# A change to a kernel

A Trainium2 kernel in raw Bass. Each change is traced through the code before it is run; then its result is given, and at the end why.

## The inputs

From the reference program:

~~~python
kernel_name = 'mk_adaln_d1_jaxref_r8_e789e4'
~~~

The reference program's inputs, by name, type and shape:

~~~text
L0_attn_hidden_states: float32 [8, 256, 256]
L0_attn_c_attn_w: float32 [256, 768]
L0_attn_c_attn_b: float32 [768]
L0_attn_c_proj_w: float32 [256, 256]
L0_attn_c_proj_b: float32 [256]
L0_attn_cam_gate: float32 [128]
L0_attn_cam_w0: float32 [1]
L0_attn_cam_w1: float32 [1]
L0_ffn_gate_weight: float32 [8, 256]
L0_ffn_gate_w: float32 [8, 176, 256]
L0_ffn_up_w: float32 [8, 176, 256]
L0_ffn_down_w: float32 [8, 256, 176]
L0_ffn_sh_gate_w: float32 [352, 256]
L0_ffn_sh_up_w: float32 [352, 256]
L0_ffn_sh_down_w: float32 [256, 352]
L0_c: float32 [8, 256]
L0_wmod: float32 [256, 1536]
~~~

## The kernel

This version passes the check below. Parts that the changes do not touch are left out, as marked.

~~~python
from contextlib import ExitStack
import numpy as np
import concourse.bass as bass
from concourse import mybir
ALU = mybir.AluOpType
ACT = mybir.ActivationFunctionType
F32 = mybir.dt.float32
F32R = mybir.dt.float32r
BF16 = mybir.dt.bfloat16
U32 = mybir.dt.uint32
I32 = mybir.dt.int32
AX = mybir.AxisListType
ds = bass.ds
P = 128
EPS = 1e-5
GUARD = 0.25
HEAD_DIM = 16
SCALE = float(HEAD_DIM) ** -0.5
LAYER_DEPTH = 0.5
META = 4
SKIP = 1 << 20
def adaln_block(nc, x_in, w_qkv, b_cols, w_proj, b_proj, gate_col, cam_w0, cam_w1,
                router_t, gu_t, down_t, sh_gu_t, sh_down_t, c_t, w_mod, out):
    B, S, D = x_in.shape
    NE = router_t.shape[1]
    F = down_t.shape[1]
    FS = sh_down_t.shape[0]
    KD = D // P
    TT = S // P
    T = B * S
    NPAIR = B // 2
    NT = (2 * T + NE * (P - 1)) // P
    REGION = T + P
    ROW = D + META
    FH = F // 2
    FT = [(f, min(P, FS - f)) for f in range(0, FS, P)]
    UNR = 3
    assert D == KD * P == 256 and S == TT * P == 256 and NT % UNR == 0 and F <= 256
    with ExitStack() as ctx:
        def sb(name, shape, dt=F32):
            return ctx.enter_context(nc.sbuf_tensor(name, shape, dt))
        def hilo(name, shape):
            return sb(name + "_hi", shape, F32R), sb(name + "_lo", shape, F32R)
        def sem(name):
            return ctx.enter_context(nc.semaphore(name))
# ... lines 46 to 100 left out
        s_h2_ready = sem("h2_ready")
        s_h2t_done = sem("h2t_done")
        s_h2_hi = sem("h2_hi")
        s_h2_lo = sem("h2_lo")
        s_lg_done = sem("lg_done")
        s_max2 = sem("max2")
        s_max1 = sem("max1")
# ... lines 108 to 131 left out
        s_h2_chain = sem("h2_chain")
        s_lg_copied = sem("lg_copied")
        s_rstd1 = sem("rstd1")
        s_rstd2 = sem("rstd2")
# ... lines 136 to 199 left out
        modrow = nc.dram_tensor("modrow", (B, 5 * D), F32, kind="Internal").ap()
        x1_dram = nc.dram_tensor("x1_dram", (B, S, D), F32, kind="Internal").ap()
        routed_in = nc.dram_tensor("routed_in", (NE * REGION, ROW), F32, kind="Internal").ap()
        routed_out = nc.dram_tensor("routed_out", (2 * T, D), F32, kind="Internal").ap()
        ident = sb("ident", [P, P])
        before = sb("before", [P, P], BF16)
# ... lines 206 to 213 left out
        lw = sb("lw", [P, 4])
        wrt = hilo("wrt", [P, KD, NE])
        wsgu = hilo("wsgu", [P, KD, 2 * FS])
        wsd = hilo("wsd", [P, len(FT), D])
        h2T = hilo("h2T", [P, KD, T])
        sacol = sb("sacol", [P, 2 * KD, B])
        h2all = sb("h2all", [P, B * TT, ROW])
        lgall = sb("lgall", [P, T])
        eps_t = sb("eps_t", [P, 2 * TT])
        minus_half = sb("minus_half", [P, 2 * TT])
# ... lines 224 to 227 left out
        def hilo_attention(name, shape):
            return tuple(attention_weights.enter_context(nc.sbuf_tensor(name + x, shape, F32R)) for x in ("_hi", "_lo"))
        wqkv = hilo_attention("wqkv", [P, KD, 3 * D])
        wproj = hilo_attention("wproj", [P, KD, D])
        psum = [ctx.enter_context(nc.psum_tensor(f"bank{i}", [P, 512], F32)) for i in range(8)]
        def parts(t, *idx):
            return t[0][idx], t[1][idx]
        def mm3(pe, out_ap, l, r, start, stop):
            pe.matmul(out_ap, l[1], r[0], start=start, stop=False)
            pe.matmul(out_ap, l[0], r[1], start=False, stop=False)
            return pe.matmul(out_ap, l[0], r[0], start=False, stop=stop)
        with ExitStack() as early:
            def tb(name, shape, dt=F32):
                return early.enter_context(nc.sbuf_tensor(name, shape, dt))
# ... lines 242 to 254 left out
            def staged(name):
                return stage[:, spans[name][0]:spans[name][1]]
            with nc.Block() as block:
# ... lines 258 to 298 left out
                def _(act):
# ... lines 300 to 312 left out
                    act.activation(wqkv[0][:, :, D:3 * D], q3[:, :, D:3 * D], ACT.Copy).then_inc(s_whi, 1)
                    for src, name, dst in ((s_wproj_in, "proj", wproj), (s_wrt_in, "rt", wrt), (s_wsgu_in, "sgu", wsgu)):
                        act.wait_ge(src, 16)
                        act.activation(dst[0][:], staged(name).rearrange("p (k n) -> p k n", k=KD),
# ... lines 317 to 322 left out
                def _(dve):
# ... lines 324 to 375 left out
                    dve.tensor_scalar(sacol[:, KD:2 * KD, :], mt[:, KD:2 * KD, :], 1.0, None, ALU.add).then_inc(s_sacol_ready, 1)
                    for n, (name, dst) in enumerate((("proj", wproj), ("rt", wrt), ("sgu", wsgu))):
                        dve.wait_ge(s_whi, 3 + n)
                        dve.tensor_tensor(dst[1][:], staged(name).rearrange("p (k n) -> p k n", k=KD),
# ... lines 380 to 405 left out
        with ExitStack() as attention:
            def tb(name, shape, dt=F32):
                return attention.enter_context(nc.sbuf_tensor(name, shape, dt))
            def two(name, shape, dt=F32):
                return [tb(f"{name}{u}", shape, dt) for u in range(2)]
            def two_hilo(name, shape):
                return [(tb(f"{name}{u}_hi", shape, F32R), tb(f"{name}{u}_lo", shape, F32R)) for u in range(2)]
# ... lines 413 to 417 left out
            QT = two_hilo("QT", [P, KD, S])
            KT = two_hilo("KT", [P, KD, S])
            VV = two_hilo("VV", [P, TT, D])
# ... lines 421 to 423 left out
            PT = two_hilo("PT", [P, KD, S])
# ... lines 425 to 436 left out
            rl = two("rl", [P, 2, TT])
            Sb, TR, CO, QK = psum[0:2], psum[2:4], psum[4:6], psum[6:8]
            def bank(t, a=2):
                return t[:, :].rearrange("p (a n) -> p a n", a=a)
            wq_ = lambda k, m: parts(wqkv, slice(None), k, slice(m * P, (m + 1) * P))
            def pe_xt(pe, b, u):
                pe.wait_ge(s_xn_ready, b + 1)
                for d in range(KD):
                    for t in range(TT):
                        last = pe.transpose(TR[u][:, d * S + t * P:d * S + (t + 1) * P],
                                            xa[u][:, t, d * P:(d + 1) * P], ident[:])
                last.then_inc(s_xt_done, 1)
            def pe_qk(pe, b, u):
                pe.wait_ge(s_h_lo, b + 1)
                if u == 1:
                    pe.wait_ge(s_qk_hi, b)
                    pe.wait_ge(s_qk_lo, b)
                for half, dst in enumerate(QK):
                    for m in range(KD):
                        for k in range(KD):
                            last = mm3(pe, dst[:, m * S:(m + 1) * S], wq_(k, half * KD + m),
                                       parts(hT[u], slice(None), k), k == 0, k == KD - 1)
                    last.then_inc(s_qk_done, 1)
            def pe_v(pe, b, u):
                for t in range(TT):
                    for k in range(KD):
                        last = mm3(pe, QK[u][:, t * D:(t + 1) * D],
                                   parts(hT[u], slice(None), k, slice(t * P, (t + 1) * P)),
                                   parts(wqkv, slice(None), k, slice(2 * D, 3 * D)), k == 0, k == KD - 1)
                last.then_inc(s_v_done, 1)
            def pe_scores(pe, b, u, second):
                if second:
                    pe.wait_ge(s_qp_hi, b + 1)
                    pe.wait_ge(s_qp_lo, b + 1)
                else:
                    pe.wait_ge(s_qk_hi, b + 1)
                    pe.wait_ge(s_qk_lo, b + 1)
                ks = KD if second else 1
                for t in range(TT):
                    for k in range(ks):
                        last = mm3(pe, Sb[u][:, t * S:(t + 1) * S],
                                   parts(QT[u], slice(None), k, slice(t * P, (t + 1) * P)),
                                   parts(KT[u], slice(None), k), k == 0, k == ks - 1)
                last.then_inc(s_s2_done if second else s_s1_done, 1)
            def pe_pt(pe, b, u, second):
                pe.wait_ge(s_exp2 if second else s_norm1, b + 1)
                for k in range(TT):
                    for t in range(TT):
                        last = pe.transpose(TR[u][:, k * S + t * P:k * S + (t + 1) * P],
                                            pr[u][:, t, k * P:(k + 1) * P], ident[:])
                last.then_inc(s_pt2_done if second else s_pt1_done, 1)
            def pe_ctx(pe, b, u, second):
                if second:
                    pe.wait_ge(s_pt2_hi, b + 1)
                    pe.wait_ge(s_pt2_lo, b + 1)
                else:
                    pe.wait_ge(s_pt1_hi, b + 1)
                    pe.wait_ge(s_pt1_lo, b + 1)
                    pe.wait_ge(s_v_hi, b + 1)
                    pe.wait_ge(s_v_lo, b + 1)
                for m in range(KD if second else 1):
                    for k in range(TT):
                        last = mm3(pe, CO[u][:, m * S:(m + 1) * S],
                                   parts(VV[u], slice(None), k, slice(m * P, (m + 1) * P)),
                                   parts(PT[u], slice(None), k), k == 0, k == TT - 1)
                last.then_inc(s_c2_done if second else s_c1_done, 1)
            def pe_out(pe, b, u):
                pe.wait_ge(s_ctx_hi, b + 1)
                pe.wait_ge(s_ctx_lo, b + 1)
                for t in range(TT):
                    for m in range(KD):
                        last = mm3(pe, CO[u][:, t * D:(t + 1) * D],
                                   parts(PT[u], slice(None), m, slice(t * P, (t + 1) * P)),
                                   parts(wproj, slice(None), m), m == 0, m == KD - 1)
                last.then_inc(s_o_done, 1)
            def pe_h2t(pe, b, u):
                pe.wait_ge(s_h2_ready, b + 1)
                for d in range(KD):
                    for t in range(TT):
                        last = pe.transpose(TR[u][:, d * S + t * P:d * S + (t + 1) * P],
                                            h2[u][:, t, d * P:(d + 1) * P], ident[:])
                last.then_inc(s_h2t_done, 1)
            def pe_logits(pe, b, u):
                pe.wait_ge(s_h2_hi, b + 1)
                pe.wait_ge(s_h2_lo, b + 1)
                for k in range(KD):
                    last = mm3(pe, Sb[u][0:NE, 0:S], parts(wrt, slice(None), k),
                               parts(h2T, slice(None), k, ds(b * S, S)), k == 0, k == KD - 1)
                last.then_inc(s_lg_done, 1)
            def act_exp(act, b, u, second):
                act.wait_ge(s_max2 if second else s_max1, b + 1)
                i = int(second)
                for t in range(TT):
                    last = act.activation(pr[u][:, t, :], Sb[u][:, t * S:(t + 1) * S], ACT.Exp,
                                          bias=nm[u][:, i, t:t + 1], accum_out=ls[u][:, i, t:t + 1])
                last.then_inc(s_exp2 if second else s_exp1, 1)
            def act_norm(act, b, u):
                act.wait_ge(s_rl1, b + 1)
                for t in range(TT):
                    last = act.activation(pr[u][:, t, :], pr[u][:, t, :], ACT.Copy, scale=rl[u][:, 0, t:t + 1])
                last.then_inc(s_norm1, 1)
            def act_copy(act, ready, b, dst, src, done):
                act.wait_ge(ready, b + 1)
                act.activation(dst, src, ACT.Copy).then_inc(done, 1)
            def act_h(act, b, u):
                act.wait_ge(s_xt_done, b + 1)
                for d in range(KD):
                    last = act.activation(ht[u][:, d, :], TR[u][:, d * S:(d + 1) * S], ACT.Identity,
                                          scale=sacol[:, KD + d, ds(b, 1)], bias=sacol[:, d, ds(b, 1)])
                last.then_inc(s_ht_ready, 1)
            def act_qk(act, b, u):
                for half, dst in enumerate((QT, KT)):
                    act.wait_ge(s_qk_done, 2 * b + 1 + half)
                    for m in range(KD):
                        last = act.activation(dst[u][0][:, m, :], QK[half][:, m * S:(m + 1) * S], ACT.Identity,
                                              bias=cols[:, half * KD + m:half * KD + m + 1])
                last.then_inc(s_qk_hi, 1)
            def act_tanh(act, b, u):
                act.wait_ge(s_c1_done, b + 1)
                act.activation(th[u][:], CO[u][:, 0:S], ACT.Tanh, scale=cols[:, 3 * KD:3 * KD + 1],
                               bias=cols[:, 3 * KD + 1:3 * KD + 2]).then_inc(s_tanh_done, 1)
            def act_ctx(act, b, u):
                act.wait_ge(s_c2_done, b + 1)
                act.activation(PT[u][0][:], bank(CO[u]), ACT.Copy).then_inc(s_ctx_hi, 1)
            def dve_max(dve, b, u, second):
                dve.wait_ge(s_s2_done if second else s_s1_done, b + 1)
                dve.tensor_reduce(nm[u][:, int(second), :], bank(Sb[u]), AX.X, ALU.max,
                                  negate=True).then_inc(s_max2 if second else s_max1, 1)
            def dve_rl(dve, b, u, second):
                i = int(second)
                dve.wait_ge(s_exp2 if second else s_exp1, b + 1)
                dve.reciprocal(rl[u][:, i, :], ls[u][:, i, :]).then_inc(s_rl2 if second else s_rl1, 1)
            def dve_lo(dve, ready, b, src, hi, lo, done):
                dve.wait_ge(ready, b + 1)
                dve.tensor_tensor(lo, src, hi.bitcast(F32), ALU.subtract).then_inc(done, 1)
            def dve_h(dve, b, u):
                dve.wait_ge(s_ht_ready, b + 1)
                dve.tensor_copy(hT[u][0][:], ht[u][:]).then_inc(s_h_hi, 1)
                dve.wait_ge(s_h_hi, b + 1)
                dve.tensor_tensor(hT[u][1][:], ht[u][:], hT[u][0][:].bitcast(F32), ALU.subtract).then_inc(s_h_lo, 1)
            def biased_lo(dve, dst, src, bias, m):
                return dve.scalar_tensor_tensor(dst[1][:, m, :], src[:, m * S:(m + 1) * S], bias,
                                                dst[0][:, m, :].bitcast(F32), ALU.add, ALU.subtract)
            def dve_qk(dve, b, u):
                dve.wait_ge(s_qk_hi, b + 1)
                for half, dst in enumerate((QT, KT)):
                    for m in range(KD):
                        last = biased_lo(dve, dst[u], QK[half], cols[:, half * KD + m:half * KD + m + 1], m)
                last.then_inc(s_qk_lo, 1)
            def dve_qp(dve, b, u):
                dve.wait_ge(s_tanh_done, b + 1)
                dve.wait_ge(s_qf_ready, b + 1)
                dve.scalar_tensor_tensor(qf[u][:], th[u][:], lw[:, 3:4], qf[u][:], ALU.mult, ALU.add).then_inc(s_qp_ready, 1)
            def dve_x1(dve, b, u):
                dve.wait_ge(s_o_done, b + 1)
                dve.wait_ge(s_rl2, b + 1)
                dve.wait_ge((s_mb0_in, s_mb1_in)[u], 8 * (b - u + 2))
                for t in range(TT):
                    last = dve.scalar_tensor_tensor(yb[u][:, t, :], CO[u][:, t * D:(t + 1) * D], rl[u][:, 1, t:t + 1],
                                                    mb[u][:, 0, :], ALU.mult, ALU.mult)
                last.then_inc(s_y_ready, 1)
            def dve_stats(dve, p, src, bst, mv, spare, stats, var, ready):
                for u in range(2):
                    dve.wait_ge(*ready(u))
                    for t in range(TT):
                        last = dve.bn_stats(bst[:, u * TT + t, :], src[u][:, t, :])
                last.then_inc(stats, 1)
                dve.wait_ge(stats, 2 * p + 1)
                dve.memset(spare[:], 0.0).then_inc(stats, 1)
                for j in range(2 * TT):
                    last = dve.bn_aggr(mv[:, j, :], bst[:, j, :])
                last.then_inc(var, 1)
            def dve_ln1_stats(dve, p):
                dve_stats(dve, p, xa, bst1, mv1, spare1, s_stats1, s_var1, lambda u: ((s_xa0_in, s_xa1_in)[u], 16 * (p + 1)))
            def dve_ln2_stats(dve, p):
                dve_stats(dve, p, xr, bst2, mv2, spare2, s_stats2, s_var2, lambda u: (s_x1_ready, 2 * p + 1 + u))
            def dve_normalise(dve, p, rstd, src, dst, mv, rs, done):
                dve.wait_ge(rstd, 2 * p + 2)
                for u in range(2):
                    for t in range(TT):
                        j = u * TT + t
                        last = dve.tensor_scalar(dst[u][:, t, :], src[u][:, t, :], mv[:, j, 0:1], rs[:, j:j + 1],
                                                 ALU.subtract, ALU.mult)
                    last.then_inc(done, 1)
            def pool_xg(pool, b, u):
                pool.wait_ge((s_xr0_in, s_xr1_in)[u], 8 * (b - u + 2))
                pool.wait_ge((s_mb0_in, s_mb1_in)[u], 8 * (b - u + 2))
                pool.tensor_tensor(xr[u][:], xr[u][:], mb[u][:, 1:2, :].to_broadcast([P, TT, D]), ALU.add).then_inc(s_xg_ready, 1)
            def pool_rstd(pool, p, var, mv, rs, rstd):
                pool.wait_ge(var, p + 1)
                pool.tensor_tensor(rs[:], mv[:, :, 1], eps_t[:], ALU.add).then_inc(rstd, 1)
                pool.wait_ge(rstd, 2 * p + 1)
                pool.tensor_tensor(rs[:], rs[:], minus_half[:], ALU.pow).then_inc(rstd, 1)
            def pool_qf(pool, b, u):
                pool.wait_ge(s_qk_lo, b + 1)
                pool.tensor_tensor(qf[u][:], QT[u][0][:, 0, :].bitcast(F32), QT[u][1][:, 0, :].bitcast(F32),
                                   ALU.add).then_inc(s_qf_ready, 1)
            def pool_x1(pool, b, u):
                pool.wait_ge(s_xg_ready, b + 1)
                pool.wait_ge(s_y_ready, b + 1)
                pool.tensor_tensor(xr[u][:], xr[u][:], yb[u][:], ALU.add).then_inc(s_x1_ready, 1)
            def pool_h2(pool, b, u):
                pool.wait_ge(s_xn2_ready, b + 1)
                if not (type(b) is int and b < 2):
                    pool.wait_ge((s_h2c0, s_h2c1)[u], 8 * (b - u))
                pool.tensor_tensor(h2[u][:], yb[u][:], mb[u][:, 2:3, :].to_broadcast([P, TT, D]), ALU.mult).then_inc(s_h2_chain, 1)
                pool.wait_ge(s_h2_chain, b + 1)
                pool.tensor_tensor(h2[u][:], h2[u][:], mb[u][:, 3:4, :].to_broadcast([P, TT, D]), ALU.add).then_inc(s_h2_ready, 1)
            def pair_of(p):
                return ((2 * p, 0), (2 * p + 1, 1))
            def pe_front(pe, p):
                for b, u in pair_of(p):
                    pe_xt(pe, b, u)
                for b, u in pair_of(p):
                    pe_qk(pe, b, u)
            def pe_turn(pe, p, post, front):
                for b, u in pair_of(p):
                    pe_scores(pe, b, u, False)
                for b, u in pair_of(p):
                    pe_v(pe, b, u)
                for b, u in pair_of(p):
                    pe_pt(pe, b, u, False)
                for b, u in pair_of(p):
                    pe_ctx(pe, b, u, False)
                if front:
                    for b, u in pair_of(p + 1):
                        pe_xt(pe, b, u)
                for b, u in pair_of(p):
                    pe_scores(pe, b, u, True)
                if front:
                    pe_qk(pe, 2 * p + 2, 0)
                for b, u in pair_of(p):
                    pe_pt(pe, b, u, True)
                for b, u in pair_of(p):
                    pe_ctx(pe, b, u, True)
                if front:
                    pe_qk(pe, 2 * p + 3, 1)
                if post:
                    for b, u in pair_of(p - 1):
                        pe_h2t(pe, b, u)
                pe_out(pe, 2 * p, 0)
                if post:
                    for b, u in pair_of(p - 1):
                        pe_logits(pe, b, u)
                pe_out(pe, 2 * p + 1, 1)
                if post:
                    pe.wait_ge(s_lg_copied, 2 * p)
            def act_turn(act, p, post, front):
                for b, u in pair_of(p):
                    act_exp(act, b, u, False)
                act_norm(act, 2 * p, 0)
                act_copy(act, s_v_done, 2 * p, VV[0][0][:], bank(QK[0]), s_v_hi)
                act_norm(act, 2 * p + 1, 1)
                act_copy(act, s_pt1_done, 2 * p, PT[0][0][:], bank(TR[0]), s_pt1_hi)
                act_copy(act, s_v_done, 2 * p + 1, VV[1][0][:], bank(QK[1]), s_v_hi)
                act_copy(act, s_pt1_done, 2 * p + 1, PT[1][0][:], bank(TR[1]), s_pt1_hi)
                for b, u in pair_of(p):
                    act_tanh(act, b, u)
                for b, u in pair_of(p):
                    act_copy(act, s_qp_ready, b, QT[u][0][:, 0, :], qf[u][:], s_qp_hi)
                if front:
                    for b, u in pair_of(p + 1):
                        act_h(act, b, u)
                for b, u in pair_of(p):
                    act_exp(act, b, u, True)
                for b, u in pair_of(p):
                    act_copy(act, s_pt2_done, b, PT[u][0][:], bank(TR[u]), s_pt2_hi)
                if front:
                    act_qk(act, 2 * p + 2, 0)
                for b, u in pair_of(p):
                    act_ctx(act, b, u)
                if front:
                    act_qk(act, 2 * p + 3, 1)
                if post:
                    act_post(act, p - 1)
            def act_post(act, p):
                for b, u in pair_of(p):
                    act_copy(act, s_h2t_done, b, h2T[0][:, :, ds(b * S, S)], bank(TR[u]), s_h2_hi)
                for b, u in pair_of(p):
                    act_copy(act, s_lg_done, b, lgall[0:NE, ds(b * S, S)], Sb[u][0:NE, 0:S], s_lg_copied)
            def dve_turn(dve, p, post, front):
                for b, u in pair_of(p):
                    dve_max(dve, b, u, False)
                if front:
                    dve_ln1_stats(dve, p + 1)
                for b, u in pair_of(p):
                    dve_rl(dve, b, u, False)
                for b, u in pair_of(p):
                    dve_lo(dve, s_v_hi, b, bank(QK[u]), VV[u][0][:], VV[u][1][:], s_v_lo)
                    dve_lo(dve, s_pt1_hi, b, bank(TR[u]), PT[u][0][:], PT[u][1][:], s_pt1_lo)
                if front:
                    dve_normalise(dve, p + 1, s_rstd1, xa, xa, mv1, rs1, s_xn_ready)
                for b, u in pair_of(p):
                    dve_qp(dve, b, u)
                for b, u in pair_of(p):
                    dve_lo(dve, s_qp_hi, b, qf[u][:], QT[u][0][:, 0, :], QT[u][1][:, 0, :], s_qp_lo)
                if front:
                    dve_h(dve, 2 * p + 2, 0)
                for b, u in pair_of(p):
                    dve_max(dve, b, u, True)
                if post:
                    dve_ln2_stats(dve, p - 1)
                if front:
                    dve_h(dve, 2 * p + 3, 1)
                for b, u in pair_of(p):
                    dve_rl(dve, b, u, True)
                for b, u in pair_of(p):
                    dve_lo(dve, s_pt2_hi, b, bank(TR[u]), PT[u][0][:], PT[u][1][:], s_pt2_lo)
                if post:
                    dve_normalise(dve, p - 1, s_rstd2, xr, yb, mv2, rs2, s_xn2_ready)
                if front:
                    dve_qk(dve, 2 * p + 2, 0)
                for b, u in pair_of(p):
                    dve_lo(dve, s_ctx_hi, b, bank(CO[u]), PT[u][0][:], PT[u][1][:], s_ctx_lo)
                if front:
                    dve_qk(dve, 2 * p + 3, 1)
                if post:
                    dve_h2_lo(dve, p - 1)
                for b, u in pair_of(p):
                    dve_x1(dve, b, u)
            def dve_h2_lo(dve, p):
                for b, u in pair_of(p):
                    dve_lo(dve, s_h2_hi, b, bank(TR[u]), h2T[0][:, :, ds(b * S, S)], h2T[1][:, :, ds(b * S, S)], s_h2_lo)
            def pool_turn(pool, p, post, front):
                if front:
                    pool_rstd(pool, p + 1, s_var1, mv1, rs1, s_rstd1)
                if post:
                    pool_rstd(pool, p - 1, s_var2, mv2, rs2, s_rstd2)
                    for b, u in pair_of(p - 1):
                        pool_h2(pool, b, u)
                if front:
                    pool_qf(pool, 2 * p + 2, 0)
                    pool_qf(pool, 2 * p + 3, 1)
                for b, u in pair_of(p):
                    pool_xg(pool, b, u)
                for b, u in pair_of(p):
                    pool_x1(pool, b, u)
            def sp_front(sp, p):
                for b, u in pair_of(p):
                    if not (type(p) is int and p == 0):
                        sp.wait_ge(s_xt_done, b - 1)
                    sp.dma_start(xa[u][:], x_in[ds(b, 1)].rearrange("o (t p) d -> p (o t) d", p=P)).then_inc((s_xa0_in, s_xa1_in)[u], 16)
            def sp_mid(sp, p, first):
                for b, u in pair_of(p):
                    if not first:
                        sp.wait_ge(s_h2_ready, b - 1)
                    sp.dma_start(mb[u][:], modrow[ds(b, 1), 0:4 * D].to_broadcast([P, 4 * D]).rearrange("p (j d) -> p j d", d=D)).then_inc((s_mb0_in, s_mb1_in)[u], 16)
                    if not first:
                        sp.wait_ge((s_x1_out0, s_x1_out1)[u], 8 * (b - u))
                    sp.dma_start(xr[u][:], x_in[ds(b, 1)].rearrange("o (t p) d -> p (o t) d", p=P)).then_inc((s_xr0_in, s_xr1_in)[u], 16)
            def sp_store(sp, p):
                for b, u in pair_of(p):
                    sp.wait_ge(s_x1_ready, b + 1)
                    sp.dma_start(x1_dram[ds(b, 1)].rearrange("o (t p) d -> p (o t) d", p=P), xr[u][:]).then_inc((s_x1_out0, s_x1_out1)[u], 16)
            def sp_keep(sp, p):
                for b, u in pair_of(p):
                    sp.wait_ge(s_h2_ready, b + 1)
                    sp.dma_start(h2all[:, ds(b * TT, TT), 0:D], h2[u][:]).then_inc((s_h2c0, s_h2c1)[u], 16)
            with nc.Block() as block:
                @block.sync
                def _(sp):
                    sp_front(sp, 0)
                    sp_front(sp, 1)
                    sp_mid(sp, 0, True)
                    with sp.Fori(1, NPAIR - 1) as p:
                        sp_front(sp, p + 1)
                        sp_store(sp, p - 1)
                        sp_mid(sp, p, False)
                        sp_keep(sp, p - 1)
                    p = NPAIR - 1
                    sp_store(sp, p - 1)
                    sp_mid(sp, p, False)
                    sp_keep(sp, p - 1)
                    sp_store(sp, p)
                    sp_keep(sp, p)
                    for x in (s_x1_out0, s_x1_out1, s_h2c0, s_h2c1):
                        sp.wait_ge(x, 16 * NPAIR)
                @block.gpsimd
                def _(pool):
                    pool_rstd(pool, 0, s_var1, mv1, rs1, s_rstd1)
                    for b, u in pair_of(0):
                        pool_qf(pool, b, u)
                    pool_turn(pool, 0, False, True)
                    with pool.Fori(1, NPAIR - 1) as p:
                        pool_turn(pool, p, True, True)
                    p = NPAIR - 1
                    pool_turn(pool, p, True, False)
                    pool_rstd(pool, p, s_var2, mv2, rs2, s_rstd2)
                    for b, u in pair_of(p):
                        pool_h2(pool, b, u)
                @block.scalar
                def _(act):
                    for b, u in pair_of(0):
                        act_h(act, b, u)
                    for b, u in pair_of(0):
                        act_qk(act, b, u)
                    act_turn(act, 0, False, True)
                    with act.Fori(1, NPAIR - 1) as p:
                        act_turn(act, p, True, True)
                    act_turn(act, NPAIR - 1, True, False)
                    act_post(act, NPAIR - 1)
                @block.vector
                def _(dve):
                    dve_ln1_stats(dve, 0)
                    dve_normalise(dve, 0, s_rstd1, xa, xa, mv1, rs1, s_xn_ready)
                    for b, u in pair_of(0):
                        dve_h(dve, b, u)
                    for b, u in pair_of(0):
                        dve_qk(dve, b, u)
                    dve_turn(dve, 0, False, True)
                    with dve.Fori(1, NPAIR - 1) as p:
                        dve_turn(dve, p, True, True)
                    dve_turn(dve, NPAIR - 1, True, False)
                    p = NPAIR - 1
                    dve_ln2_stats(dve, p)
                    dve_normalise(dve, p, s_rstd2, xr, yb, mv2, rs2, s_xn2_ready)
                    dve_h2_lo(dve, p)
                @block.tensor
                def _(pe):
                    pe_front(pe, 0)
                    pe_turn(pe, 0, False, True)
                    with pe.Fori(1, NPAIR - 1) as p:
                        pe_turn(pe, p, True, True)
                    pe_turn(pe, NPAIR - 1, True, False)
                    p = NPAIR - 1
                    for b, u in pair_of(p):
                        pe_h2t(pe, b, u)
                    for b, u in pair_of(p):
                        pe_logits(pe, b, u)
        attention_weights.close()
        with ExitStack() as ffn:
            def tb(name, shape, dt=F32):
                return ffn.enter_context(nc.sbuf_tensor(name, shape, dt))
            def ring(name, n, shape, dt=F32):
                return [tb(f"{name}{r}", shape, dt) for r in range(n)]
            def ring_hilo(name, n, shape):
                return [(tb(f"{name}{r}_hi", shape, F32R), tb(f"{name}{r}_lo", shape, F32R)) for r in range(n)]
            W1 = KD * 2 * F
            wgu = (tb("wgu_hi", [P, KD, NE * 2 * F], F32R), tb("wgu_lo", [P, KD, NE * 2 * F], F32R))
            wdn = (tb("wdn_hi", [FH, 2, NE * D], F32R), tb("wdn_lo", [FH, 2, NE * D], F32R))
            wstage = ring("wstage", 2, [P, W1 + 2 * D])
            res = tb("res", [P, B, TT, D])
            gball = lgall[:].rearrange("p (b o d) -> p b o d", b=B, o=1)
            x1b = ring("x1b", 2, [P, TT, D])
            sact = ring("sact", 2, [P, S])
            aact = ring("aact", 2, [P, S])
            aT = ring_hilo("aT", 2, [P, len(FT), S])
            og = ring("og", 2, [P, TT, D])
            xt_in = ring("xt_in", 4, [P, ROW])
            eT = [tuple(h[:, 0, q * S:(q + 1) * S].rearrange("p (k n) -> p k n", k=KD) for h in h2T) for q in range(4)]
            avT = [tuple(h[0:FH, 1, q * S:(q + 1) * S].rearrange("p (k n) -> p k n", k=2) for h in h2T) for q in range(2)]
            sg = [wstage[q][:, 0:F] for q in range(2)]
            av = [wstage[q][:, F:2 * F] for q in range(2)]
            yo = [wstage[q % 2][:, 2 * F + q // 2 * D:2 * F + (q // 2 + 1) * D] for q in range(4)]
            second = ring("second", 2, [P, 1])
            wt = ring("wt", 2, [P, 1])
            dest = ring("dest", 4, [P, 1], U32)
            NR = T // P
            NG = NE // 2
            taken = [0]
            def scratch(*shape):
                n = int(np.prod(shape))
                at = B // 2 * TT * D + taken[0]
                taken[0] += n
                flat = res[:].rearrange("p b t d -> p (b t d)")[:, at:at + n]
                names = "abc"[:len(shape)]
                return flat.rearrange(f"p ({' '.join(names)}) -> p {' '.join(names)}", **dict(zip(names, shape)))
            r_sc = scratch(NR, NE)
            r_mx = scratch(NR)
            r_gm = scratch(NR, NG)
            r_gt, r_eq = (lgall[:, i * NR * NE * NE:(i + 1) * NR * NE * NE].rearrange("p (t j i) -> p t j i", j=NE, i=NE)
                          for i in range(2))
            r_grank = scratch(NR, NG)
            r_rank = scratch(NR, NE)
            r_sel = scratch(2, NR, NE)
            r_both = scratch(NR, NE // 2).bitcast(BF16)
            r_pos = scratch(NR, NE)
            r_tmp = scratch(2, NR, NE)
            r_slot = scratch(2, NR)
            slot_u = tb("slot_u", [P, 2, NR], U32)
            r_w = scratch(2, NR)
            r_at = scratch(2, NR)
            r_cnt = scratch(NE)
            r_last = scratch(NE)
            r_end = scratch(NE, T // P)
# ... lines 922 to 926 left out
            def gu_stage(r):
                return wstage[r][:, 0:W1].rearrange("p (k n) -> p k n", k=KD)
            def dn_stage(r):
                return wstage[r][0:FH, W1:].rearrange("p (j n) -> p j n", j=2)
            def bank2(t, n=256):
                return t[:, 0:2 * n].rearrange("p (a n) -> p a n", a=2)
            GUb = [psum[0:3], psum[3:6]]
            DN = psum[6:8]
            XTb, EGU, ATb, EDN = psum[0:2], psum[2:4], psum[4:6], psum[6:8]
            LOG = psum[6][:, 0:NR * NE]
            RNK = psum[7][:, 0:NR * NE]
            TOT = psum[7][:, NR * NE:(NR + 1) * NE]
            def pe_logits_t(pe):
                for j in range(NR):
                    last = pe.transpose(LOG[:, j * NE:(j + 1) * NE], lgall[0:NE, j * P:(j + 1) * P], ident[0:NE, 0:NE])
                last.then_inc(s_lt_done, 1)
            def pe_rank(pe):
                pe.wait_ge(s_both_ready, 1)
                pe.matmul(RNK, before[:], r_both.rearrange("p t e -> p (t e)"), start=True, stop=False)
                for j in range(NR - 1):
                    pe.matmul(RNK[:, (j + 1) * NE:].rearrange("p (t e) -> p t e", e=NE), ones[:],
                              r_both[:, j:j + 1, :].to_broadcast([P, NR - 1 - j, NE]), start=False, stop=(j == NR - 2))
                for j in range(NR):
                    last = pe.matmul(TOT, ones[:], r_both[:, j, :], start=(j == 0), stop=(j == NR - 1))
                last.then_inc(s_rank_done, 1)
            def dve_route_scores(dve):
                dve.wait_ge(s_lt_done, 1)
                L = LOG.rearrange("p (t e) -> p t e", e=NE)
                dve.tensor_reduce(r_mx, L, AX.X, ALU.max).then_inc(s_rt_a, 1)
                dve.wait_ge(s_rt_a, 1)
                dve.tensor_tensor(r_sc, L, r_mx.unsqueeze(2).to_broadcast([P, NR, NE]), ALU.subtract).then_inc(s_rt_a, 1)
            def act_route(act):
                act.wait_ge(s_rt_a, 2)
                act.activation(r_sc, r_sc, ACT.Exp).then_inc(s_rt_exp, 1)
            def dve_route_select(dve):
                k = [0]
                def done(ins):
                    ins.then_inc(s_rt_b, 1)
                    k[0] += 1
                    return k[0]
# ... lines 967 to 1015 left out
                def done(ins):
                    ins.then_inc(s_rt_c, 1)
                    k[0] += 1
                    return k[0]
# ... lines 1020 to 1037 left out
                def done(ins):
                    ins.then_inc(s_tab, 1)
                    k[0] += 1
                    return k[0]
# ... lines 1042 to 1078 left out
            def pool_scatter(pool):
                pool.wait_ge(s_slots_ready, 1)
                for j in range(NR):
                    for i in range(2):
                        pool.indirect_dma_start(
                            out=routed_in, out_offset=bass.IndirectOffsetOnAxis(slot_u[:, i, j:j + 1], 0),
                            in_=h2all[:, j, :], in_offset=None).then_inc(s_scattered, 16)
            def sp_weights(sp, e, r):
                if 2 <= e < 2 + NEP:
                    sp.wait_ge(s_split_pool, e - 1)
                elif e >= 2 + NEP:
                    sp.wait_ge(s_split_dve, e - 1 - NEP)
                sp.dma_start(gu_stage(r), gu_t[:, ds(e, 1), :].rearrange("(k p) o n -> p k (o n)", p=P)).then_inc((s_est0_in, s_est1_in)[r], 16)
                sp.dma_start(dn_stage(r), down_t[ds(e, 1)].rearrange("o (j p) n -> p (o j) n", p=FH)).then_inc((s_est0_in, s_est1_in)[r], 16)
            def act_weights(act, e, r):
                act.wait_ge((s_est0_in, s_est1_in)[r], 16 * (e - r) + 32)
                act.activation(wgu[0][:, :, ds(e * (2 * F), 2 * F)], gu_stage(r), ACT.Copy)
                act.activation(wdn[0][:, :, ds(e * D, D)], dn_stage(r), ACT.Copy).then_inc(s_ew_hi, 1)
            NEP = 3
            def lo_gu(eng, e, r):
                eng.wait_ge(s_ew_hi, e + 1)
                return eng.tensor_tensor(wgu[1][:, :, ds(e * (2 * F), 2 * F)], gu_stage(r),
                                         wgu[0][:, :, ds(e * (2 * F), 2 * F)].bitcast(F32), ALU.subtract)
            def lo_dn(eng, e, r):
                return eng.tensor_tensor(wdn[1][:, :, ds(e * D, D)], dn_stage(r),
                                         wdn[0][:, :, ds(e * D, D)].bitcast(F32), ALU.subtract)
            def pool_weights(pool, e, r):
                lo_gu(pool, e, r)
                lo_dn(pool, e, r).then_inc(s_split_pool, 1)
            def sp_shared(sp, b, u, first):
                if not first:
                    sp.wait_ge(s_res_ready, b - 1)
                sp.dma_start(x1b[u][:], x1_dram[ds(b, 1)].rearrange("o (t p) d -> p (o t) d", p=P)).then_inc((s_x1b0_in, s_x1b1_in)[u], 16)
            def pe_shared_up(pe, b, u, first):
                if not first:
                    pe.wait_ge(s_act_mul, len(FT) * (b - 1))
                for j, (f, m) in enumerate(FT):
                    for g in range(2):
                        for k in range(KD):
                            last = mm3(pe, GUb[u][j][0:m, g * S:(g + 1) * S],
                                       parts(wsgu, slice(None), k, slice(g * FS + f, g * FS + f + m)),
                                       parts(h2T, slice(None), k, ds(b * S, S)), k == 0, k == KD - 1)
                    last.then_inc(s_shgu_done, 1)
            def SJ(u, j):
                return (u * len(FT) + j) % 2
            def act_shared(act, b, u):
                def hi(j):
                    f, m = FT[j]
                    act.wait_ge(s_act_mul, b * len(FT) + j + 1)
                    act.activation(aT[u][0][0:m, j, :], aact[SJ(u, j)][0:m, :], ACT.Copy).then_inc(s_a_hi, 1)
# ... lines 1129 to 1138 left out
                def lo(j):
                    f, m = FT[j]
                    dve.wait_ge(s_a_hi, b * len(FT) + j + 1)
                    dve.tensor_tensor(aT[u][1][0:m, j, :], aact[SJ(u, j)][0:m, :], aT[u][0][0:m, j, :].bitcast(F32),
                                      ALU.subtract).then_inc(s_a_lo, 1)
# ... lines 1144 to 1161 left out
            def pe_shared_down(pe, b, u, first):
                if not first:
                    pe.wait_ge(s_og_ready, b - 1)
                pe.wait_ge(s_a_lo, len(FT) * (b + 1))
                for t in range(TT):
                    for j, (f, m) in enumerate(FT):
                        last = mm3(pe, DN[u][:, t * D:(t + 1) * D],
                                   parts(aT[u], slice(0, m), j, slice(t * P, (t + 1) * P)),
                                   parts(wsd, slice(0, m), j), j == 0, j == len(FT) - 1)
                last.then_inc(s_shdn_done, 1)
            def dve_shared_scale(dve, b, u):
                dve.wait_ge(s_shdn_done, b + 1)
                dve.wait_ge(s_gb_in, 16)
                dve.wait_ge((s_x1b0_in, s_x1b1_in)[u], 8 * (b - u + 2))
                dve.tensor_tensor(og[u][:], bank2(DN[u]), gball[:, ds(b, 1)].rearrange("p b o d -> p (b o) d").to_broadcast([P, TT, D]),
                                  ALU.mult).then_inc(s_og_ready, 1)
            def dve_shared_add(dve, b, u):
                dve.wait_ge(s_og_ready, b + 1)
                dve.tensor_tensor(res[:, ds(b, 1)].rearrange("p o t d -> p (o t) d"), og[u][:], x1b[u][:], ALU.add).then_inc(s_res_ready, 1)
            def sp_tile(sp, t, r, first):
                sp.wait_ge(s_table_ready, 1)
                row = sp.value_load(tile_u[0:1, 1, ds(t, 1)], min_val=0, max_val=NE * REGION - P)
                if not first:
                    sp.wait_ge(s_pad_out, 16 * NE)
                    sp.wait_ge(s_ea_ready, t - 3)
                sp.dma_start(xt_in[r][:], routed_in[ds(row, P), :]).then_inc(tile_sems[r], 16)
            tile_sems = [s_tile0_in, s_tile1_in, s_tile2_in, s_tile3_in]
            out_sems = [s_tile0_out, s_tile1_out, s_tile2_out, s_tile3_out]
            def tile_wait(t, r):
                return 4 * (t - r) + 16
            def pe_tile_in(pe, t, r):
                pe.wait_ge(tile_sems[r], tile_wait(t, r))
                for d in range(KD):
                    last = pe.transpose(XTb[r % 2][:, d * P:(d + 1) * P], xt_in[r][:, d * P:(d + 1) * P], ident[:])
                last.then_inc(s_ext_done, 1)
            def pe_expert(pe, experts, t, r):
                pe.wait_ge(s_table_ready, 1)
                pe.reg_load(experts[r], tile_u[0:1, 0, ds(t, 1)])
            def expert_of(pe, experts, r):
                return pe.snap(experts[r], min_val=0, max_val=NE - 1)
            def pe_tile_up(pe, experts, t, r):
                e = expert_of(pe, experts, r)
                pe.wait_ge(s_ex_lo, t + 1)
                for k in range(KD):
                    last = mm3(pe, EGU[r % 2][:, 0:2 * F], parts(eT[r], slice(None), k),
                               parts(wgu, slice(None), k, ds(e * (2 * F), 2 * F)), k == 0, k == KD - 1)
                last.then_inc(s_egu_done, 1)
            def pe_tile_act(pe, t, r):
                pe.wait_ge(s_ea_ready, t + 1)
                for j in range(2):
                    last = pe.transpose(ATb[r % 2][0:FH, j * P:(j + 1) * P], av[r % 2][:, j * FH:(j + 1) * FH], ident[:])
                last.then_inc(s_eat_done, 1)
            def pe_tile_down(pe, experts, t, r):
                e = expert_of(pe, experts, r)
                pe.wait_ge(s_ea_lo, t + 1)
                for j in range(2):
                    last = mm3(pe, EDN[r % 2][:, 0:D], parts(avT[r % 2], slice(None), j),
                               parts(wdn, slice(None), j, ds(e * D, D)), j == 0, j == 1)
                last.then_inc(s_edn_done, 1)
            def act_tile_in(act, t, r):
                act.wait_ge(s_ext_done, t + 1)
                act.activation(eT[r][0], bank2(XTb[r % 2], P), ACT.Copy).then_inc(s_ex_hi, 1)
            def act_tile_silu(act, t, r):
                act.wait_ge(s_egu_done, t + 1)
                act.activation(sg[r % 2], EGU[r % 2][:, 0:F], ACT.Silu).then_inc(s_esilu, 1)
            def act_tile_act(act, t, r):
                act.wait_ge(s_eat_done, t + 1)
                act.activation(avT[r % 2][0], bank2(ATb[r % 2], P)[0:FH], ACT.Copy).then_inc(s_ea_hi, 1)
            def act_tile_out(act, t, r, first):
                act.wait_ge(s_edn_done, t + 1)
                if not first:
                    act.wait_ge(out_sems[r], 4 * (t - r))
                act.activation(yo[r], EDN[r % 2][:, 0:D], ACT.Copy).then_inc(s_ey_ready, 1)
            def dve_tile_in(dve, t, r):
                dve.wait_ge(s_ex_hi, t + 1)
                dve.tensor_tensor(eT[r][1], bank2(XTb[r % 2], P), eT[r][0].bitcast(F32), ALU.subtract).then_inc(s_ex_lo, 1)
            def dve_tile_meta(dve, t, r):
                q = r % 2
                dve.wait_ge(tile_sems[r], tile_wait(t, r))
                if not (type(t) is int and t < 4):
                    dve.wait_ge(out_sems[r], 4 * (t - r))
                dve.tensor_tensor(second[q][:], xt_in[r][:, D + 2:D + 3], eid_f[:, ds(t, 1)], ALU.not_equal).then_inc(s_esecond, 1)
                dve.wait_ge(s_esecond, t + 1)
                dve.scalar_tensor_tensor(wt[q][:], xt_in[r][:, D + 1:D + 2], second[q][:, 0:1], xt_in[r][:, D:D + 1],
                                         ALU.mult, ALU.add)
                dve.scalar_tensor_tensor(dest[r][:], second[q][:], float(T), xt_in[r][:, D + 3:D + 4],
                                         ALU.mult, ALU.add).then_inc(s_emeta, 1)
            def dve_tile_act(dve, t, r):
                q = r % 2
                dve.wait_ge(s_emeta, t + 1)
                dve.wait_ge(s_esilu, t + 1)
                dve.scalar_tensor_tensor(av[q], sg[q], wt[q][:, 0:1], EGU[q][:, F:2 * F],
                                         ALU.mult, ALU.mult).then_inc(s_ea_ready, 1)
            def dve_tile_lo(dve, t, r):
                q = r % 2
                dve.wait_ge(s_ea_hi, t + 1)
                dve.tensor_tensor(avT[q][1], bank2(ATb[q], P)[0:FH], avT[q][0].bitcast(F32), ALU.subtract).then_inc(s_ea_lo, 1)
            def pool_tile(pool, t, r):
                pool.wait_ge(s_emeta, t + 1)
                pool.wait_ge(s_ey_ready, t + 1)
                pool.indirect_dma_start(out=routed_out, out_offset=bass.IndirectOffsetOnAxis(dest[r][:, 0:1], 0),
                                        in_=yo[r], in_offset=None,
                                        bounds_check=2 * T - 1, oob_is_err=False).then_inc(out_sems[r], 16)
            def steps(eng, one):
                for t in range(4):
                    one(t, t, t >= 1, True, True)
                with eng.Fori(1, (NT - 3) // 4) as i:
                    for v in range(4):
                        one(4 * i + v, v, True, True, True)
                for t in range(NT - 3, NT):
                    one(t, t % 4, True, t < NT - 1, False)
            LASTT = NT - 1
# ... lines 1274 to 1276 left out
            def on_pool(b):
                return b % 4 == 3
            def fin_count(b, step):
                return 3 * sum(on_pool(c) == on_pool(b) for c in range(b)) + step
            def final(eng, b, fin):
                eng.wait_ge(y_sems[b], 32)
                eng.tensor_tensor(y_all[0][:, b], y_all[0][:, b], y_all[1][:, b], ALU.add).then_inc(fin, 1)
                eng.wait_ge(fin, fin_count(b, 1))
                eng.tensor_tensor(y_all[0][:, b], y_all[0][:, b], gball[:, b].to_broadcast([P, TT, D]), ALU.mult).then_inc(fin, 1)
                eng.wait_ge(fin, fin_count(b, 2))
                eng.tensor_tensor(res[:, b], res[:, b], y_all[0][:, b], ALU.add).then_inc(fin, 1)
            with nc.Block() as block:
                @block.sync
                def _(sp):
# ... lines 1291 to 1295 left out
                    def padding(e):
                        sp.wait_ge(s_pad_written, 2)
                        sp.wait_ge(s_pad_ready, 1)
                        row = sp.value_load(pad_u[0:1, e:e + 1], min_val=0, max_val=NE * REGION - P)
                        sp.dma_start(routed_in[ds(row, P), :], pad[:]).then_inc(s_pad_out, 16)
                    for b in range(2, B):
                        sp_weights(sp, b, b % 2)
# ... lines 1303 to 1325 left out
                def _(pool):
                    pool.memset(pad[:], 0.0).then_inc(s_pad_written, 1)
                    pool.wait_ge(s_pad_written, 1)
                    pool.memset(pad[:, D + META - 1:D + META], float(SKIP)).then_inc(s_pad_written, 1)
                    for e in range(NEP):
                        pool_weights(pool, e, e % 2)
                    pool_scatter(pool)
                    for t in range(NT):
                        pool_tile(pool, t, t % 4)
                    for b in range(B):
                        if on_pool(b):
                            final(pool, b, s_fin_pool)
# ... lines 1338 to 1347 left out
                    def one(t, r, back, up, ahead):
                        if up:
                            act_tile_silu(act, t + 1, (r + 1) % 4)
                        if ahead:
                            act_tile_in(act, t + 3, (r + 3) % 4)
                        act_tile_act(act, t, r)
                        if back:
                            act_tile_out(act, t - 1, (r - 1) % 4, type(t) is int and t < 5)
# ... lines 1356 to 1374 left out
                    def one(t, r, back, up, ahead):
                        if up:
                            dve_tile_meta(dve, t + 1, (r + 1) % 4)
                            dve_tile_act(dve, t + 1, (r + 1) % 4)
                        if ahead:
                            dve_tile_in(dve, t + 3, (r + 3) % 4)
                        dve_tile_lo(dve, t, r)
# ... lines 1382 to 1408 left out
                    def one(t, r, back, up, ahead):
                        if up:
                            pe_tile_up(pe, experts, t + 1, (r + 1) % 4)
                        if not (type(t) is int and t >= NT - 2):
                            pe_expert(pe, experts, t + 2, (r + 2) % 4)
                        if ahead:
                            pe_tile_in(pe, t + 3, (r + 3) % 4)
                        pe_tile_act(pe, t, r)
                        if back:
                            pe_tile_down(pe, experts, t - 1, (r - 1) % 4)
# ... lines 1419 to 1429 left out
def kernel(L0_attn_hidden_states, L0_attn_c_attn_w, L0_attn_c_attn_b, L0_attn_c_proj_w, L0_attn_c_proj_b,
# ... lines 1431 to 1434 left out
    def lay(a):
        return np.ascontiguousarray(a)
# ... lines 1437 to 1455 left out
    args = [nc.dram_tensor(n, a.shape, mybir.dt.from_np(a.dtype), kind="ExternalInput").ap() for n, a in arrays.items()]
    out = nc.dram_tensor("out", arrays["x"].shape, F32, kind="ExternalOutput").ap()
# ... lines 1458 to 1461 left out
~~~

## The check

Each version is built for the chip and then run in the instruction-level simulator with its race detector on. The run must end, and the outputs must be finite and agree with the reference within bounds. A version can fail by a data race, a semaphore race, a deadlock, NaN or inf, wrong values, a read of memory that it has not written, or a refusal by the build. The simulator fills memory that was never written with NaN and refuses most reads of bytes that still belong to an earlier tile. The race detector takes semaphore waits and drains, with what follows from them, as order. Queue order serves between TensorE's matmuls and transposes, except in the row-tile case below; on another engine it does not order a compute instruction's write after an earlier compute instruction's read, whatever the distance. It also counts as data races, when nothing orders them, two engines on one PSUM bank and 32-partition quadrant, reads included; two matmuls from different row tiles of one tiling mode into one bank and quadrant; and two Pool instructions in which different Q7 cores both read or both write the same 16 partitions, the cores being counted from each operand's start partition. A wait on an engine's compute instruction covers its earlier compute instructions. Most reads of SBUF or PSUM bytes last written under another tensor's name are refused, padding included.

## Change 1, to the kernel above

~~~diff
--- before.py
+++ after.py
@@ -520,7 +520,7 @@
                 pe.wait_ge(s_h2_hi, b + 1)
                 pe.wait_ge(s_h2_lo, b + 1)
                 for k in range(KD):
-                    last = mm3(pe, Sb[u][0:NE, 0:S], parts(wrt, slice(None), k),
+                    last = mm3(pe, TR[u][0:NE, 0:S], parts(wrt, slice(None), k),
                                parts(h2T, slice(None), k, ds(b * S, S)), k == 0, k == KD - 1)
                 last.then_inc(s_lg_done, 1)
             def act_exp(act, b, u, second):
@@ -654,6 +654,8 @@
                     pe_scores(pe, b, u, False)
                 for b, u in pair_of(p):
                     pe_v(pe, b, u)
+                if post:
+                    pe.wait_ge(s_lg_copied, 2 * p - 2)
                 for b, u in pair_of(p):
                     pe_pt(pe, b, u, False)
                 for b, u in pair_of(p):
@@ -671,16 +673,13 @@
                     pe_ctx(pe, b, u, True)
                 if front:
                     pe_qk(pe, 2 * p + 3, 1)
-                if post:
-                    for b, u in pair_of(p - 1):
-                        pe_h2t(pe, b, u)
-                pe_out(pe, 2 * p, 0)
+                for b, u in pair_of(p):
+                    pe_out(pe, b, u)
+                    if post:
+                        pe_h2t(pe, b - 2, u)
                 if post:
                     for b, u in pair_of(p - 1):
                         pe_logits(pe, b, u)
-                pe_out(pe, 2 * p + 1, 1)
-                if post:
-                    pe.wait_ge(s_lg_copied, 2 * p)
             def act_turn(act, p, post, front):
                 for b, u in pair_of(p):
                     act_exp(act, b, u, False)
@@ -713,7 +712,7 @@
                 for b, u in pair_of(p):
                     act_copy(act, s_h2t_done, b, h2T[0][:, :, ds(b * S, S)], bank(TR[u]), s_h2_hi)
                 for b, u in pair_of(p):
-                    act_copy(act, s_lg_done, b, lgall[0:NE, ds(b * S, S)], Sb[u][0:NE, 0:S], s_lg_copied)
+                    act_copy(act, s_lg_done, b, lgall[0:NE, ds(b * S, S)], TR[u][0:NE, 0:S], s_lg_copied)
             def dve_turn(dve, p, post, front):
                 for b, u in pair_of(p):
                     dve_max(dve, b, u, False)
@@ -742,10 +741,10 @@
                     dve_rl(dve, b, u, True)
                 for b, u in pair_of(p):
                     dve_lo(dve, s_pt2_hi, b, bank(TR[u]), PT[u][0][:], PT[u][1][:], s_pt2_lo)
+                if front:
+                    dve_qk(dve, 2 * p + 2, 0)
                 if post:
                     dve_normalise(dve, p - 1, s_rstd2, xr, yb, mv2, rs2, s_xn2_ready)
-                if front:
-                    dve_qk(dve, 2 * p + 2, 0)
                 for b, u in pair_of(p):
                     dve_lo(dve, s_ctx_hi, b, bank(CO[u]), PT[u][0][:], PT[u][1][:], s_ctx_lo)
                 if front:
@@ -859,6 +858,7 @@
                         pe_turn(pe, p, True, True)
                     pe_turn(pe, NPAIR - 1, True, False)
                     p = NPAIR - 1
+                    pe.wait_ge(s_lg_copied, 2 * p)
                     for b, u in pair_of(p):
                         pe_h2t(pe, b, u)
                     for b, u in pair_of(p):
~~~

### Trace

1. The hunks in order.
 - `pe_logits`: output moves from `Sb[u]` (banks 0, 1) to `TR[u]` (banks 2, 3), partitions 0:NE, columns 0:256.
 - `pe_turn`, middle: new `pe.wait_ge(s_lg_copied, 2 * p - 2)` after `pe_v`, before `pe_pt` first.
 - `pe_turn`, end: order becomes out(2p), h2t(2p-2), out(2p+1), h2t(2p-1), then both logits; the closing wait `s_lg_copied >= 2p` goes.
 - `act_post`: logits are copied from `TR[u]`.
 - `dve_turn`: `dve_qk(2p+2, 0)` moves ahead of `dve_normalise(p-1)`.
 - PE tail: new `pe.wait_ge(s_lg_copied, 2 * p)` before the last `pe_h2t`.

2. Does `pe_logits` overwrite `TR[u]` while the transposed h2 is still being read? The readers are `act_copy(act, s_h2t_done, b, ..., bank(TR[u]), s_h2_hi)` and `dve_lo(dve, s_h2_hi, b, bank(TR[u]), ..., s_h2_lo)`. `pe_logits` waits for both semaphores at b+1. For b=0 they must reach 1, so bank 2 has been read; for b=1 they must reach 2, so bank 3 has been read. While PE writes bank 2, ACT or DVE may be in bank 3 only. In a middle turn p=3, b=4 needs 5 and b=5 needs 6. Nothing is left unordered here.

3. Who may touch `TR[u]` between the logits and their ACT copy? The ACT copy waits `s_lg_done >= b + 1`, and its columns and partitions are the ones the matmuls write. The next PE write to TR in program order is `pe_pt(..., False)` of the following turn; `pe_scores` writes Sb and `pe_v` writes QK. That `pe_pt` now sits behind `s_lg_copied >= 2p-2`. By hand:
 - turn 1 needs 0, and no logits have run before it;
 - turn 2 needs 2, and turn 1 ran logits 0 and 1;
 - turn 3 needs 4, and turns 1 and 2 ran logits 0 to 3;
 - the last turn, p=NPAIR-1, needs 2p-2, which is every logit of pairs up to p-2.
 The count equals all copies outstanding. Later TR writes in the turn (`pe_xt`, `pe_pt` second, `pe_h2t`, `pe_logits`) follow that wait on PE.

4. The tail: the last turn runs logits for pair NPAIR-2, giving 2(NPAIR-1) copies in all. The new wait asks for 2p with p=NPAIR-1, the same number. The final `pe_h2t` therefore writes TR after both copies. Its logits again wait for the `h2_hi` and `h2_lo` readers.

5. Do other accesses lose an order with the removed closing wait? The old wait guarded Sb, which logits no longer use. The other Sb readers are the maximum on DVE and `act_exp`. `pe_pt` second waits `s_exp2 >= b + 1`, and `act_exp` waits `s_max2`, so Sb is free before the next `pe_scores`. QK before `pe_v`: `pe_scores` waits `s_qk_hi` and `s_qk_lo` at 2p+1, then 2p+2, covering both readers. CO before the next `pe_ctx`: DVE's `pt1_lo` comes after `dve_x1` on the vector engine, and `pe_ctx` waits for it. None of these depended on `s_lg_copied`.

6. Does the new `pe_h2t` placement hit a busy TR? `pe_h2t(2p-2, 0)` writes bank 2. Bank 2's last contents are the second PT transposes, and `pe_ctx` second waited for `s_pt2_hi` and `s_pt2_lo` at 2p+1 and 2p+2. `pe_out` touches CO, PT and wproj only. The arguments `b - 2` over `pair_of(p)` are 2p-2 and 2p-1, so `s_h2t_done` still rises in batch order. `pe_out` second is issued with CO[1] guarded by `s_ctx_lo >= 2p+2`.

7. Can the interleave deadlock? `pe_h2t(2p-2)` holds back `pe_out(2p+1)`, and needs `s_h2_ready >= 2p-1`. Pool's `pool_h2` needs `s_xn2_ready`, from DVE's normalise, and for reused h2 the SP copies of pair p-2, issued by `sp_keep` one iteration earlier. DVE's normalise needs `s_rstd2 >= 2p`, made by Pool after `s_var2 >= p`, whose stats stand earlier on DVE. None of these needs `pe_out(2p+1)`. DVE's `dve_h2_lo` does need `h2t(2p-1)`, but `s_ctx_lo` for both batches is issued before it, so both `pe_out` calls can go. ACT issues both `act_ctx` and `act_qk(2p+3)` before `act_post`. The chain has no cycle.

8. The moved `dve_qk(2p+2, 0)`: it waits `s_qk_hi >= 2p+3`. ACT makes that after the pt2 copies, from `pe_qk(2p+2, 0)`, which PE issues before `pe_pt` second and which needs `dve_h(2p+2)`, earlier on DVE. No part needs the normalise. The later `pe_qk(2p+3, 1)` waits `s_qk_lo >= 2p+3`, now met sooner.

9. Did the normalise's `s_rstd2` wait protect what `dve_qk` overwrites, `QT[0][1]` and `KT[0][1]`? Pool's read in `pool_qf(2p)` is covered by `s_qf_ready`, awaited in `dve_qp` earlier. PE's second scores are covered through `s_pt2_hi`, which follows `s_pt2_done` on PE, awaited by the preceding `dve_lo`. The overwrite stands ordered on both sides.

10. And `yb`, written by the normalise, read by `pool_h2`, then written by `dve_x1(p)`? `dve_h2_lo` still precedes `dve_x1`. It waits `s_h2_hi`, hence `s_h2t_done`, hence `s_h2_ready` for both batches. The shift leaves that chain whole. The h2 buffer reread by `pe_h2t` is likewise freed before the next `pool_h2`, through `s_xn2_ready` of the next turn.

11. Accumulation bits: TR now mixes matmul groups with transposes. Each logits group begins with `start` at k==0, and per the Trainium skill's PSUM page that clears the bits over the bank and the quadrants written; the group is then uninterrupted. Would a following fp32 transpose add onto logits? TR already takes fp32 transposes repeatedly at the same columns, which that page says set the bits, with right values, so `pe.transpose` overwrites. No bit state carries over.

12. Legality: the logits output is fp32, one bank, 256 columns, partition start 0; all operands use the full 128-row contraction, so no row tiles differ. ACT reads PSUM and writes `lgall` in SBUF. The lines left out of the FFN do not decide this, as the FFN stands in a later Block.

13. Weighing: no race, count mismatch or cycle was found. The riskiest new access is the next turn's `pe_pt` writing over logits in `TR[u]`, closed by `pe.wait_ge(s_lg_copied, 2 * p - 2)`, with the tail closed by `2 * p`. The forecast is that the version passes.

Verdict before the run: it passes the check (chance of passing: 93 in 100).

### Result

The version passed the check.

## Why change 1 passed

A near version failed with a data race:

~~~text
PsumBankConflict: PSUM bank conflict (core 0): PE WRITE(bank2) and the earlier Activation READ(bank2) both use PSUM bank 2, partitions 0-31, and nothing orders them: the earlier instruction is Activation instruction #170 and engine PE is only synchronized with Activation instructions through #169.
Prior Instruction I-794 : ACT Activation wait:S[lg_done]>=5 out=[dt.float32@lgall_set+1024:[[2048, 8], [1, 256]]] in=[dt.float32@bank2_set:[[512, 8], [1, 256]], 0, 1, 0] func=ActivationFunctionType.Copy  update:S[lg_copied]++1
[cut]
~~~

From that version to this one:

~~~diff
--- before.py
+++ after.py
@@ -674,9 +674,8 @@
                 if front:
                     pe_qk(pe, 2 * p + 3, 1)
-                pe_out(pe, 2 * p, 0)
-                if post:
-                    for b, u in pair_of(p - 1):
-                        pe_h2t(pe, b, u)
-                pe_out(pe, 2 * p + 1, 1)
+                for b, u in pair_of(p):
+                    pe_out(pe, b, u)
+                    if post:
+                        pe_h2t(pe, b - 2, u)
                 if post:
                     for b, u in pair_of(p - 1):
@@ -860,4 +859,5 @@
                     pe_turn(pe, NPAIR - 1, True, False)
                     p = NPAIR - 1
+                    pe.wait_ge(s_lg_copied, 2 * p)
                     for b, u in pair_of(p):
                         pe_h2t(pe, b, u)
~~~

Logits now land in `TR[u]`, so every later PE write to those banks must follow the ACT copy out of them. The easiest place to miss is after the Fori. The last turn runs logits for pair NPAIR-2, and the next PE writes to TR are the tail's `pe_h2t`, which itself waits only for `s_h2_ready`. The in-turn `pe.wait_ge(s_lg_copied, 2 * p - 2)` stops two copies short of this.

The near version lacked the tail wait. Its message names an Activation read of bank2 with `lg_done>=5`, so b=4, u=0. `lgall` has 2048 columns, so B=8 and NPAIR=4; b=4 belongs to pair 2, whose logits run in the last turn, p=3. The printed part of the message does not name the PE write. In the printed code, the next PE write to bank 2 after the logits of b=4 is the tail's `pe_h2t(6, 0)`. The other hunk only reorders work ahead of those logits. The added `pe.wait_ge(s_lg_copied, 2 * p)` asks for 6, all copies of b=0 to 5.

Inside the turns, 2p-2 asks for 0, 2, 4 at p=1, 2, 3, exactly the copies outstanding. The rule, two engines on one PSUM bank and quadrant need an order, reads included, comes from the check and the message; the Trainium skill's PSUM page gives the same hazard for the chip.

The trace in hindsight. Step 4 decided it, with step 3 for the turns: the tail's 2p equals 2(NPAIR-1), which is 6 here. Step 11 has false words: "No bit state carries over". The Trainium skill's PSUM page says fp32 transposes set the bits and that bits persist until the next `first_mm` in that bank and quadrant. State does carry over; what makes the logits sound is their own `start` at k==0. That step's claim that `pe.transpose` overwrites was an inference from repeated use, which the simulator pass supports for these inputs only. Step 2 calls p=3 a middle turn, but with NPAIR=4 it is the last one; its counts of 5 and 6 are right. The recounted waits in steps 2, 3, 6, 7, 8 and 9 hold. The pass settles the deadlock doubt of step 7 and the moved `dve_qk` for the simulator. The declarations of `yb`, `qf` and `h2` are among the left-out lines, so steps 9 and 10 take it that these buffers share no bytes with others.

To carry over. When a result moves to a PSUM bank that another phase reuses, match each next writer, the one after the loop included, with a wait whose count covers the last read. An in-loop wait sized for the previous turn does not cover the tail.
